# A change to a kernel

A Trainium2 kernel in raw Bass. Each change is traced through the code before it is run; then its result is given, and at the end why.

## The inputs

From the reference program:

~~~python
kernel_name = 'mk_adaln_ffn_d2_seqx_r4_0ea196'
~~~

The reference program's inputs, by name, type and shape:

~~~text
x: float32 [8, 512, 256]
itok_B_0_8: int32 [8]
itok_B_0_7: int32 [8]
L0_cond_W1: float32 [10, 256, 64]
L0_cond_b1: float32 [10, 64]
L0_cond_W2: float32 [10, 64, 256]
L0_cond_b2: float32 [10, 256]
L0_cond_gamma: float32 [10, 256]
L0_cond_beta: float32 [10, 256]
L0_ffn_W1: float32 [1024, 256]
L0_ffn_b1: float32 [1024]
L0_ffn_W2: float32 [256, 1024]
L0_ffn_b2: float32 [256]
L1_cond_weight: float32 [8, 256, 256]
L1_cond_bias: float32 [8, 256]
L1_ffn_w1: float32 [1024, 256]
L1_ffn_conv_w: float32 [1024, 1, 3]
L1_ffn_conv_b: float32 [1024]
L1_ffn_w2: float32 [256, 1024]
~~~

## The kernel

This version passes the check below. Parts that the changes do not touch are left out, as marked.

~~~python
from contextlib import ExitStack
import numpy as np
import concourse.bass as bass
from concourse import mybir
ALU = mybir.AluOpType
ACT = mybir.ActivationFunctionType
AX_X = mybir.AxisListType.X
F32 = mybir.dt.float32
F16 = mybir.dt.float16
BF16 = mybir.dt.bfloat16
I32 = mybir.dt.int32
U16 = mybir.dt.uint16
P = 128
OFFSET = 1536.0
ROUND = float(3 << 22) + 0x6600
QMAX = 127.0
INTEGER = float(3 << 22)
CODE = 128.0
UNIT = 2.0 ** -24
QEPS = 1e-5
LN_EPS = 1e-5
def build_program(nc, t):
    B, S, D = t["x"].shape
    H = t["w1a"].shape[1]
    A = t["cw1"].shape[2]
    L = t["cw1"].shape[0]
    NS = t["cwl1"].shape[0]
    KD = D // P
    KH = H // P
    TB = S // P
    PAIRS = B * TB // 2
    NW = float(H * D)
    assert TB == 4 and KD == 2 and KH == 8 and S == 512 and A == 64 and B % 2 == 0
    with ExitStack() as ctx:
        def sb(name, shape, dt=F32):
            return ctx.enter_context(nc.sbuf_tensor(name, shape, dt))
        def sem(name):
            return ctx.enter_context(nc.semaphore(name))
        def sems(name, n):
            return [sem(f"{name}{k}") for k in range(n)]
        def wait(eng, s, n):
            if isinstance(n, int) and n <= 0:
                return
            eng.wait_ge(s, n)
        psum = ctx.enter_context(nc.psum_tensor("banks", [P, 8, 512], F32))
        def bank(k, n=1):
            return psum[:, k, :] if n == 1 else psum[:, k:k + n, :]
        def bank16(k, dt):
            return psum[:, k, :].bitcast(dt)
        id32 = sb("id32", [P, P])
        id16 = sb("id16", [P, P], F16)
        idb = sb("idb", [P, P], BF16)
        ones = sb("ones", [P, P])
# ... lines 54 to 57 left out
        ids_sb = sb("ids_sb", [1, 2 * B], I32)
# ... lines 59 to 61 left out
        wsum = sb("wsum", [P, 4])
        tiny = sb("tiny", [P, 1])
        ws = sb("ws", [P, 4])
# ... lines 65 to 71 left out
        w_up0 = tern[0][:, :].rearrange("p (k h) -> p k h", k=KD)
        w_dn0 = tern[1][:, :].rearrange("p (k d) -> p k d", k=KH)
        w_up1 = tern[2][:, :].rearrange("p (k h) -> p k h", k=KD)
        w_dn1 = tern[3][:, :].rearrange("p (k d) -> p k d", k=KH)
        x2T = sb("x2T", [P, TB, KD, P])
        xT = [sb("xT", [P, KD, S]), x2T[:, :, :, :].rearrange("p a k c -> p (a k c)").rearrange("p (k s) -> p k s", k=KD)]
# ... lines 78 to 85 stand in the diff
        xx = [sb("xx", [P, 2, D]), dqb[0][:, :].rearrange("p (a d) -> p a d", a=2)]
        sums = [sb(f"sums{k}", [P, 2]) for k in range(2)]
        nmean = [sb(f"nmean{k}", [P, 2]) for k in range(2)]
        ssq = [sb(f"ssq{k}", [P, 2]) for k in range(2)]
        squares_out = [sb(f"squares{k}", [P, D], BF16)[:, :] for k in range(4)]
        vare = [sb(f"vare{k}", [P, 2]) for k in range(2)]
        rstd = [sb(f"rstd{k}", [P, 2]) for k in range(2)]
        zg = sb("zg", [P, 2, D])
# ... lines 94 to 108 left out
        r1 = [sb(f"r1_{k}", [P, H], U16) for k in range(TB)]
        q1T = [sb(f"q1T{k}", [P, KH, P], BF16) for k in range(TB)]
        b1row, b1rest = g1[1], g1[0]
# ... lines 112 to 119 stand in the diff
        s_ones = sem("s_ones")
        s_hone = sem("s_hone")
        s_raw = sems("s_raw", 4)
        s_wsum = sem("s_wsum")
        s_wtot = sem("s_wtot")
        s_wsc = sem("s_wsc")
        s_low = sem("s_low")
        s_tern = sems("s_tern", 4)
# ... lines 128 to 130 left out
        s_ldid = sem("s_ldid")
        s_ldb2 = sem("s_ldb2")
        s_ids = sem("s_ids")
        s_ldT = sems("s_ldT", 2)
# ... lines 135 to 141 stand in the diff
        s_xx = sem("s_xx")
        s_nmean = sems("s_nmean", PAIR)
        s_ssq = sem("s_ssq")
        s_vare = sem("s_vare")
        s_rstd = sem("s_rstd")
        s_zg = sem("s_zg")
        s_z = sem("s_z")
# ... lines 149 to 153 left out
        s_split = sems("s_split", 3)
        s_qc = sem("s_qc")
        s_zT = sem("s_zT")
        s_qT = sem("s_qT")
# ... lines 158 to 164 left out
        s_r1 = sems("s_r1", TB)
        s_q1T = sems("s_q1T", TB)
# ... lines 167 to 193 left out
        s2 = [sb(f"s2_{k}", [P, 1]) for k in range(2)]
        qs2 = [sb(f"qs2_{k}", [P, 1]) for k in range(2)]
        dq2 = [sb(f"dq2_{k}", [P, 1]) for k in range(TB)]
# ... lines 197 to 205 stand in the diff
        s_tabz = sem("s_tabz")
        s_ldtab = sem("s_ldtab")
        s_subj = sem("s_subj")
        s_table = sem("s_table")
        p_dq2 = sem("p_dq2")
        p_xT = sems("p_xT", 2)
        p_xTe = sems("p_xTe", 2)
        p_lin = sems("p_lin", 2)
        p_y = sems("p_y", 2)
# ... lines 215 to 218 left out
        p_ry = sems("p_ry", 2)
        p_yT = sem("p_yT")
        p_yTe = sem("p_yTe")
        p_bc = sem("p_bc")
        p_bce = sem("p_bce")
# ... lines 224 to 231 left out
        p_cT = sems("p_cT", TB)
        p_silu = sems("p_silu", TB)
        p_am2 = sem("p_am2")
        p_s2 = sem("p_s2")
        p_qs2 = sems("p_qs2", TB)
        p_r2 = sems("p_r2", TB)
        p_q2T = sems("p_q2T", TB)
        p_dn = sems("p_dn", TB)
        p_o = sems("p_o", TB)
        p_st = sems("p_st", 2)
        def item(ap, n):
            return ap[bass.ds(n, 1)].squeeze(0)
        def on(op, b, *k):
            if 0 <= b < B:
                op(b, *k)
        def later(op, b):
            if b > 0:
                on(op, b)
# ... lines 250 to 254 left out
        def pair(b, p):
            return PAIR * b + p + 1
# ... lines 257 to 267 left out
        xT_tiles = t["xT"].rearrange("(k p) (b s) -> b p k s", p=P, b=B)
# ... lines 269 to 273 left out
        def _(sp):
            sp.dma_start(ids_sb[:, 0:B], t["ids0"]).then_inc(s_ids, 16)
            def language(b):
                return sp.value_load(ids_sb[0:1, bass.ds(b, 1)], min_val=0, max_val=L - 1)
            def load_adapter_weights(b):
                par = b % 2
                wait(sp, s_hmm, b - 1)
                wait(sp, s_relu, b - 1)
                lang = language(b)
                sp.dma_start(cw1[par][:, :, :], item(cw1_all, lang)).then_inc(s_ldT[par], 16)
                sp.dma_start(cb1[par][:, :], item(t["cb1"], lang)).then_inc(s_ldcb[par], 16)
            def load_second(b):
                par = b % 2
                lang = language(b)
# ... lines 288 to 302 stand in the diff
                    .then_inc(s_raw[n], 16)
            def transpose1(b, j):
                sp.wait_ge(s_r1[j], b + 1)
                wait(sp, s_dn, tile(b - 1, j))
                sp.dma_start_transpose(q1T[j][:, :, :].bitcast(U16), r1[j][:, :]).then_inc(s_q1T[j], 16)
            def slot1(s):
                on(transpose1, s - 4, 0)
                later(load_adapter_weights, s)
# ... lines 311 to 317 stand in the diff
            def load2(b):
                par = b % 2
                if b == 0:
                    sp.wait_ge(s_ids, 32)
                subj = sp.value_load(ids_sb[0:1, bass.ds(b + B, 1)], min_val=0, max_val=NS - 1)
                wait(sp, p_lin[1], b - 1)
                sp.dma_start(wl1[par][:, :, :], item(wl_all, subj)).then_inc(p_ldw[par], 16)
            def transpose2(b, k):
                sp.wait_ge(p_r2[k], b + 1)
                if b == 0 and k < 2:
                    sp.wait_ge(s_dn, tile(B - 1, k))
                if k >= 2:
                    sp.wait_ge(p_dn[k - 2], b + 1)
                else:
                    wait(sp, p_dn[k + 2], b)
                sp.dma_start_transpose(q2T[k % 2][:, :, :], r2[k % 2][:, :]).then_inc(p_q2T[k], 16)
            def store2(b, k):
                sp.wait_ge(p_o[k], b + 1)
                sp.dma_start(out_tiles[b, k], tokens(b)[:, k, :]).then_inc(p_st[k % 2], 16)
# ... lines 337 to 346 left out
            def load_ids():
                sp.dma_start(ids_sb[:, B:2 * B], t["ids1"]).then_inc(s_ids, 16)
            def load_table():
                sp.wait_ge(s_tabz, 1)
                for r in (32, 64, 96):
                    sp.dma_start(table32[r:r + NS, :], t["bl1"]).then_inc(s_ldtab, 16)
            def load_taps():
                sp.dma_start(taps[:, :, :], t["taps"].rearrange("(k p) j -> p k j", p=P)).then_inc(s_const, 16)
                sp.dma_start(convb[:, :], t["convb"]).then_inc(s_const, 16)
            def load_first_rows():
                sp.dma_start(xT[0][:, :, :], xT_tiles[0]).then_inc(s_ldT[0], 16)
                sp.wait_ge(s_ids, 16)
            def load_first_tokens():
# ... lines 360 to 370 stand in the diff
                transpose1(6, 1); transpose1(6, 2); transpose1(6, 3); load2(2); transpose1(7, 0)
                transpose1(7, 1); transpose1(7, 2); load2(3); transpose1(7, 3); transpose2(0, 0)
            run(opening, slot1, closing, slot2)
            sp.wait_ge(p_st[0], 32 * B)
            sp.wait_ge(p_st[1], 32 * B)
        @block.scalar
        def _(act):
            act.dma_start(raw[0].rearrange("p (k h) -> p k h", k=KD),
                          t["w1a"].rearrange("(k p) h -> p k h", p=P)).then_inc(s_raw[0], 16)
            act.dma_start(id32[:, :], t["ident"]).then_inc(s_ldid, 16)
# ... lines 381 to 385 left out
            act.dma_start(b2f[:, :], t["b2a"].to_broadcast([P, D])).then_inc(s_ldb2, 16)
            act.wait_ge(s_ones, 1)
            act.activation(tiny[:, :], ones[:, 0:1], ACT.Gelu)
            def scaled_weights(n):
                act.wait_ge(s_wsc, 2 * n + 2)
                act.activation(raw[n], raw[n], ACT.Copy, scale=iws[:, n:n + 1], bias=INTEGER).then_inc(s_wround, 1)
            def ternary(n):
                act.wait_ge(s_wclip, n)
                act.activation(tern[n][:, :], raw[n], ACT.Copy, bias=-INTEGER).then_inc(s_tern[n], 1)
            def identities():
                act.wait_ge(s_ldid, 16)
                act.activation(id16[:, :], id32[:, :], ACT.Copy)
                act.activation(idb[:, :], id32[:, :], ACT.Copy).then_inc(s_ident, 1)
            def weight_sum(n):
                act.wait_ge(s_raw[n], 16)
                wait(act, s_wsum, n)
                act.activation(junk, raw[n], ACT.Abs, accum_out=wsum[:, n:n + 1]).then_inc(s_wsum, 1)
            def bias_leading():
                act.wait_ge(s_wsc, 2)
                act.wait_ge(s_ldb1, 48)
                act.activation(bias9b[:, :], b1row[:, :], ACT.Copy, scale=iws[:, 0:1]).then_inc(s_b1, 1)
                act.wait_ge(s_b1, 1)
                act.activation(b1row[:, :], b1row[:, :], ACT.Copy, scale=iws[:, 0:1]).then_inc(s_b1, 1)
            def bias_middle():
                act.wait_ge(s_b1, 3)
                act.activation(bias9b[64:P, :], b1rest[64:P, :], ACT.Copy).then_inc(s_b1, 1)
            def load_rows(b):
                par = b % 2
                wait(act, s_hmm, b - 1)
                act.dma_start(xT[par][:, :, :], xT_tiles[b]).then_inc(s_ldT[par], 16)
            def load_tokens(b):
                par = b % 2
                wait(act, s_xx, pair(b - 2, 1))
                act.dma_start(tokens(b), x_tiles[b]).then_inc(s_ldx[par], 16)
            def adapter_hidden(b):
# ... lines 421 to 428 stand in the diff
                for k in range(2):
                    ins = act.activation(squares_out[2 * p + k], xx[p][:, k, :], ACT.Square, bias=nmean[p][:, k:k + 1],
                                         accum_out=ssq[p][:, k:k + 1])
                ins.then_inc(s_ssq, 1)
            def round_z(b, p):
                act.wait_ge(s_qsz, pair(b, p))
                wait(act, s_zT, pair(b, p - 1))
                for k in range(2):
                    ins = act.activation(rz[:, k, :], z[p][:, k, :], ACT.Copy, scale=qsz[p][:, k:k + 1], bias=ROUND)
                ins.then_inc(s_rz, 1)
            def untranspose_z(b, p):
# ... lines 440 to 443 left out
                act.activation(qcT[p][:, :, :].rearrange("p a c -> p (a c)"),
                               bank16(BANK_QT, BF16)[:, 512:768], ACT.Copy).then_inc(s_qT, 1)
# ... lines 446 to 452 left out
            def round1(b, j):
                act.wait_ge(s_qs1, tile(b, j))
                wait(act, s_q1T[j], 16 * b)
                act.activation(r1[j][:, :], g1[j % 2][:, :], ACT.Copy, scale=qs1[j % 2][:, 0:1],
                               bias=CODE).then_inc(s_r1[j], 1)
# ... lines 458 to 472 left out
            def lead(b, k):
                act.wait_ge(p_xT[k], b + 1)
                wait(act, p_lin[k], b)
                act.activation(x2T[:, 2 * k:2 * k + 2, :, :].rearrange("p a k c -> p (a k c)"),
                               bank(bank_x(b)), ACT.Copy).then_inc(p_xTe[k], 1)
            def evacuate(b, k):
                act.wait_ge(p_lin[k], b + 1)
                wait(act, p_ry[k], b)
                act.activation(y[:, 2 * k:2 * k + 2, :], bank(bank_y(b)).rearrange("p (a d) -> p a d", a=2),
                               ACT.Copy).then_inc(p_y[k], 1)
            def lead_q(b):
                act.wait_ge(p_yT, b + 1)
                wait(act, p_up, KH * (b - 1))
                act.activation(yT[b % 2][:, :, :], bank16(bank_y(b), F16).rearrange("p (k s) -> p k s", k=KD),
                               ACT.Copy, bias=-OFFSET).then_inc(p_yTe, 1)
            def lead_scales(b):
                act.wait_ge(p_bc, b + 1)
                if b == 0:
                    act.wait_ge(s_zg, PAIRS)
                    act.wait_ge(s_ssq, PAIRS)
                wait(act, p_a, KH * (b - 1))
                act.activation(dqb[b % 2][:, :], bank(bank_x(b)), ACT.Copy).then_inc(p_bce, 1)
# ... lines 495 to 502 left out
            def silu(b, k):
                act.wait_ge(p_cT[k], b + 1)
                if b == 0 and k < 2:
                    act.wait_ge(s_r1[k + 2], B)
                wait(act, p_r2[(k + 2) % TB], b + 1 if k >= 2 else b)
                act.activation(g2[k % 2][:, :], bank(BANK_C, 2), ACT.Silu).then_inc(p_silu[k], 1)
            def round2(b, k):
                act.wait_ge(p_qs2[k], b + 1)
                if b == 0 and k < 2:
                    act.wait_ge(s_q1T[k], 16 * B)
# ... lines 513 to 516 left out
                act.activation(r2[k % 2][:, :], g2[k % 2][:, :], ACT.Copy, scale=qs2[k % 2][:, 0:1],
                               bias=CODE).then_inc(p_r2[k], 1)
            def slot2(s):
# ... lines 520 to 535 left out
                on(lead, s, 1)
                on(last_tap, s - 1, 3)
                on(silu, s - 2, 0)
                on(last_tap, s - 1, 4)
# ... lines 540 to 546 stand in the diff
                gelu(0, 1); untranspose_z(0, 1); squares(2, 0); ternary(1); squares(2, 1); gelu(0, 2)
                round_z(1, 0); adapter_hidden(3); load_rows(4); gelu(0, 3); untranspose_z(1, 0); weight_sum(3)
                scaled_weights(2); round_z(1, 1); load_tokens(4); gelu(1, 0); gelu(1, 1); squares(3, 0)
                squares(3, 1); untranspose_z(1, 1); adapter_hidden(4); round_z(2, 0); scaled_weights(3)
                gelu(1, 2); gelu(1, 3); untranspose_z(2, 0); round_z(2, 1); load_rows(5); ternary(2)
                load_tokens(5); gelu(2, 0); gelu(2, 1); untranspose_z(2, 1); squares(4, 0); round_z(3, 0)
                gelu(2, 2); ternary(3)
# ... lines 554 to 557 left out
                evacuate(1, 1); last_tap(0, 3); lead_scales(1); last_tap(0, 4); last_tap(0, 5); lead_q(1)
                lead(2, 0); last_tap(0, 6); last_tap(0, 7); last_tap(1, 0); evacuate(2, 0); lead(2, 1)
                last_tap(1, 1); last_tap(1, 2); last_tap(1, 3); evacuate(2, 1); last_tap(1, 4); silu(0, 0)
            run(opening, slot1, closing, slot2)
        @block.gpsimd
        def _(pool):
            pool.memset(ones[:, :], 1.0).then_inc(s_ones, 1)
            pool.memset(nhalf[:, :], -0.5).then_inc(s_ident, 1)
            pool.memset(uncode[:, :], -CODE * UNIT).then_inc(s_uncode, 1)
            pool.memset(b1row[:, :], 0.0).then_inc(s_b1z, 1)
            pool.memset(table32[:, :], 0.0).then_inc(s_tabz, 1)
            pool.memset(qc[:, :, :, :], 0.0)
            def clipped_weights(n):
# ... lines 571 to 575 left out
            def bias_table():
                pool.wait_ge(s_ldid, 16)
                pool.tensor_tensor(subjects[:, :], id32[:, 32:32 + NS], id32[:, 64:64 + NS], ALU.add).then_inc(s_subj, 1)
                pool.wait_ge(s_subj, 1)
                pool.tensor_tensor(subjects[:, :], subjects[:, :], id32[:, 96:96 + NS], ALU.add).then_inc(s_subj, 1)
# ... lines 581 to 589 left out
            def negative_mean(b, p):
                pool.wait_ge(s_xx, pair(b, p))
                wait(pool, s_ssq, pair(b - 1, p))
                wait(pool, s_zg, pair(b - 1, p))
                pool.tensor_scalar(nmean[p][:, :], sums[p][:, :], -1.0 / D, 0.0, ALU.mult, ALU.add) \
                    .then_inc(s_nmean[p], 1)
            def inverse_deviation(b, p):
                pool.wait_ge(s_ssq, pair(b, p))
                wait(pool, s_z, pair(b - 1, p))
# ... lines 599 to 602 left out
            def residual(b, p):
# ... lines 604 to 606 left out
                pool.wait_ge(s_xx, pair(b, p))
                pool.tensor_tensor(xs[:, n, :, :], xs[:, n, :, :],
                                   b2f[:, :].unsqueeze(1).to_broadcast([P, 2, D]), ALU.add).then_inc(s_xb, 1)
            def split_scales(b, p):
# ... lines 611 to 613 left out
                pool.tensor_copy(parts[0], qsz[p][:, :].unsqueeze(2).to_broadcast([P, 2, 3])).then_inc(s_split[0], 1)
# ... lines 615 to 617 left out
                pool.tensor_copy(parts[1], qsr1[:, :].unsqueeze(2).to_broadcast([P, 2, 3])).then_inc(s_split[2], 1)
                pool.wait_ge(s_split[2], pair(b, p))
                pool.tensor_tensor(parts[2], qsr1[:, :].unsqueeze(2).to_broadcast([P, 2, 3]),
                                   qc[:, :, 1:2, 1].to_broadcast([P, 2, 3]), ALU.subtract).then_inc(s_qc, 1)
            def scale_of_up1(b, p):
                if b == 0:
                    pool.wait_ge(s_wsc, 1)
                pool.wait_ge(s_sz, pair(b, p))
                wait(pool, s_gelu, tile(b - 1, 2 * p + 1))
                pool.tensor_scalar(dqz[p][:, :], sz[p], ws[:, 0:1], 0.0, ALU.mult, ALU.add).then_inc(s_dqz, 1)
# ... lines 628 to 632 left out
            def scale_of_down1(b, j):
                if b == 0:
                    pool.wait_ge(s_wsc, 3)
# ... lines 636 to 649 left out
            def round_y(b, k):
                wait(pool, p_yT, b)
                pool.wait_ge(p_qsy, b + 1)
                for j in (2 * k, 2 * k + 1):
                    ins = pool.tensor_scalar(ry[:, j, :], y[:, j, :], qsy[:, j:j + 1], ROUND, ALU.mult, ALU.add)
# ... lines 655 to 673 left out
            def tap_sum(b, q):
# ... lines 675 to 677 left out
                pool.tensor_tensor(c[:, 2 * q:2 * q + 2, :], c[:, 2 * q:2 * q + 2, :],
                                   mid[q % 2][:, :, :], ALU.add).then_inc(p_sum, 1)
            def round2(b, k):
# ... lines 681 to 685 left out
                pool.tensor_scalar(r2[k % 2][:, :], g2[k % 2][:, :], qs2[k % 2][:, 0:1], CODE,
                                   ALU.mult, ALU.add).then_inc(p_r2[k], 1)
# ... lines 688 to 751 left out
                scale_of_down(0, 0); tap_sum(1, 1); middle_tap(1, 4); middle_tap(1, 5); middle_tap(1, 6)
                middle_tap(1, 7); tap_sum(1, 2); tap_sum(1, 3)
            run(opening, slot1, closing, slot2)
        @block.vector
        def _(dve):
# ... lines 757 to 763 stand in the diff
                dve.tensor_scalar(nthr[:, n:n + 1], ws[:, n:n + 1], -0.5, None, ALU.mult)
                dve.reciprocal(iws[:, n:n + 1], ws[:, n:n + 1]).then_inc(s_wsc, 1)
            def ternary(n):
                dve.wait_ge(s_wsc, 2 * n + 2)
                dve.wait_ge(s_raw[n], 16)
                dve.tensor_scalar(lowb, raw[n], nthr[:, n:n + 1], None, ALU.is_lt).then_inc(s_low, 1)
                dve.wait_ge(s_low, n + 1)
                dve.scalar_tensor_tensor(out=tern[n][:, :], in0=raw[n], scalar=thr[:, n:n + 1],
                                         in1=lowb, op0=ALU.is_gt, op1=ALU.subtract).then_inc(s_tern[n], 1)
# ... lines 773 to 775 left out
            def add_adapted(b, p):
                dve.wait_ge(s_admm, pair(b, p))
                dve.wait_ge(s_ldx[b % 2], 16 * (b // 2 + 1))
                wait(dve, s_zg, pair(b - 1, p))
                wait(dve, s_ssq, pair(b - 1, p))
                for k in range(2):
                    ins = dve.scalar_tensor_tensor(out=xx[p][:, k, :], in0=bank(BANK_AD)[:, k * D:(k + 1) * D],
                                                   scalar=1.0, in1=xs[:, PAIR * b + p, k, :], op0=ALU.mult,
                                                   op1=ALU.add, accum_out=sums[p][:, k:k + 1])
# ... lines 785 to 795 stand in the diff
                dve.wait_ge(s_rstd, pair(b, p))
# ... lines 797 to 803 stand in the diff
                dve.tensor_reduce(amz[p], z[p][:, :, :], AX_X, ALU.max, apply_absolute_value=True) \
                    .then_inc(s_amz, 1)
            def scale_z(b, p):
                dve.wait_ge(s_amz, pair(b, p))
                wait(dve, s_dqz, pair(b - 1, p))
                dve.tensor_scalar(sz[p], amz[p], QEPS, 1.0 / QMAX, ALU.max, ALU.mult).then_inc(s_sz, 1)
# ... lines 810 to 827 left out
            def final1(b, j):
# ... lines 829 to 832 left out
                dve.scalar_tensor_tensor(out=xs[:, PAIR * b + p, k, :], in0=bank(BANK_DN)[:, k * D:(k + 1) * D],
                                         scalar=dq1[j][:, 0:1], in1=xs[:, PAIR * b + p, k, :],
                                         op0=ALU.mult, op1=ALU.add).then_inc(s_x1, 1)
# ... lines 836 to 843 left out
            def scale_y(b):
                wait(dve, p_dqy, b)
                dve.wait_ge(p_amy, b + 1)
                dve.tensor_scalar(sy, amy, QEPS, 1.0 / QMAX, ALU.max, ALU.mult).then_inc(p_sy, 1)
# ... lines 848 to 852 left out
            def dequant(b, f):
                dve.wait_ge(p_up, KH * b + f + 1)
                dve.wait_ge(p_bce, b + 1)
# ... lines 856 to 858 left out
            def first_tap(b, f):
# ... lines 860 to 862 left out
                dve.scalar_tensor_tensor(out=conv[b % 2][:, f, :], in0=apad[:, f, 0:S],
                                         scalar=taps[:, f, 0:1], in1=bank(BANK_U[(KH * b + f) % 3]),
                                         op0=ALU.mult, op1=ALU.add).then_inc(p_first, 1)
# ... lines 866 to 879 left out
            def final2(b, k):
                dve.wait_ge(p_dn[k], b + 1)
                dve.wait_ge(p_dq2, TB * b + k + 1)
                dve.scalar_tensor_tensor(out=tokens(b)[:, k, :], in0=bank(BANK_D2)[:, (k % 2) * D:(k % 2 + 1) * D],
                                         scalar=dq2[k][:, 0:1], in1=tokens(b)[:, k, :],
                                         op0=ALU.mult, op1=ALU.add).then_inc(p_o[k], 1)
# ... lines 886 to 914 left out
            def slot2(s):
# ... lines 916 to 945 left out
                on(first_tap, s, 0)
                on(first_tap, s, 1)
                on(absmax2, s - 2, 3)
                on(final2, s - 2, 0)
                on(dequant, s, 3)
            def opening():
                weight_scale(0); ternary(0); add_adapted(0, 0); centre(0, 0); add_adapted(0, 1); normalise(0, 0)
                absmax_z(0, 0); scale_z(0, 0); inverse_z(0, 0); centre(0, 1); add_adapted(1, 0); normalise(0, 1)
                weight_scale(1); add_adapted(1, 1); absmax_z(0, 1); bias_last(); scale_z(0, 1); centre(1, 0)
                normalise(1, 0); inverse_z(0, 1); centre(1, 1); absmax_z(1, 0); add_adapted(2, 0); scale_z(1, 0)
                absmax1(0, 0); inverse_z(1, 0); scale1(0, 0); absmax1(0, 1); inverse1(0, 0); add_adapted(2, 1)
                weight_scale(2); normalise(1, 1); scale1(0, 1); absmax_z(1, 1); inverse1(0, 1); centre(2, 0)
                scale_z(1, 1); absmax1(0, 2); normalise(2, 0); inverse_z(1, 1); absmax1(0, 3); scale1(0, 2)
                absmax_z(2, 0); add_adapted(3, 0); inverse1(0, 2); centre(2, 1); scale_z(2, 0); scale1(0, 3)
                add_adapted(3, 1); inverse1(0, 3); final1(0, 0); normalise(2, 1); inverse_z(2, 0); absmax1(1, 0)
                weight_scale(3); absmax1(1, 1); scale1(1, 0); final1(0, 1); inverse1(1, 0); absmax_z(2, 1)
                scale1(1, 1); centre(3, 0); final1(0, 2); inverse1(1, 1); scale_z(2, 1); normalise(3, 0)
                add_adapted(4, 0); inverse_z(2, 1); absmax_z(3, 0); absmax1(1, 2); absmax1(1, 3); scale1(1, 2)
# ... lines 964 to 984 left out
        @block.tensor
        def _(pe):
            pe.wait_ge(s_ones, 1)
# ... lines 988 to 1011 stand in the diff
                par = b % 2
                pe.wait_ge(s_relu, b + 1)
                pe.wait_ge(s_ldw2[par], 32 * (b // 2 + 1))
                wait(pe, s_xx, pair(b, p - 1))
                for k in range(2):
                    c = (2 * p + k) * P
                    ins = pe.matmul(bank(BANK_AD)[:, k * D:(k + 1) * D], hT[:, c:c + P], cw2[par][:, :],
                                    start=True, stop=True)
                ins.then_inc(s_admm, 1)
            def transpose_z(b, p):
                if b == 0:
                    pe.wait_ge(s_ident, 2)
                pe.wait_ge(s_rz, pair(b, p))
                pe.wait_ge(s_qc, pair(b, p))
                wait(pe, s_qT, pair(b, p - 1))
                r16 = rz[:, :, :].bitcast(F16)
                for k in range(2):
                    for c in range(KD):
                        pe.transpose(bank16(BANK_QT, F16)[:, (k * KD + c) * P:(k * KD + c + 1) * P],
                                     r16[:, k, 2 * c * P:2 * (c + 1) * P:2], id16[:, :])
                for k in range(2):
                    ins = pe.transpose(bank16(BANK_QT, BF16)[:, 512 + k * P:512 + (k + 1) * P],
                                       qc[:, k, :, :].rearrange("p i j -> p (i j)"), idb[:, :])
                ins.then_inc(s_zT, 1)
            def up1(b, j):
                p, k = j // 2, j % 2
                if b == 0:
                    pe.wait_ge(s_tern[0], 1)
                    pe.wait_ge(s_b1, 5)
                    pe.wait_ge(s_wsc, 4)
                pe.wait_ge(s_qT, pair(b, p))
                wait(pe, s_gelu, tile(b, j - 2))
                for m in range(2):
                    o = bank(BANK_UP + 2 * k + m)
                    for c in range(KD):
                        pe.matmul(o, qT[p][:, k, c, :], w_up0[:, c, m * 512:(m + 1) * 512], start=(c == 0), stop=False)
                    ins = pe.matmul(o, qcT[p][:, k, :], bias9b[:, m * 512:(m + 1) * 512], start=False, stop=True)
                ins.then_inc(s_up, 1)
            def down1(b, j):
                k = j % 2
                if b == 0:
                    pe.wait_ge(s_tern[1], 1)
                    pe.wait_ge(s_uncode, 1)
                    pe.wait_ge(s_colsum, 1)
                pe.wait_ge(s_q1T[j], 16 * (b + 1))
                wait(pe, s_x1, tile(b, j - 1))
                o = bank(BANK_DN)[:, k * D:(k + 1) * D]
                for c in range(KH):
                    pe.matmul(o, q1T[j][:, c, :].bitcast(F16), w_dn0[:, c, :], start=(c == 0), stop=False)
                ins = pe.matmul(o, uncode[:, :], colsum[1][:, :], start=False, stop=True)
                ins.then_inc(s_dn, 1)
            def slot1(s):
# ... lines 1064 to 1066 left out
                once(s, B, transpose_x, 0, 0)
                on(adapter_out, s, 0)
                on(down1, s - 4, 3)
                once(s, B, transpose_x, 0, 1)
                on(up1, s - 2, 0)
                on(down1, s - 3, 0)
# ... lines 1073 to 1078 stand in the diff
            def transpose_x(b, k):
# ... lines 1080 to 1089 stand in the diff
                    for j in range(KD):
                        c = (a * KD + j) * P
                        ins = pe.transpose(bank(bank_x(b))[:, c:c + P], tokens(b)[:, 2 * k + a, j * P:(j + 1) * P],
                                           id32[:, :])
                ins.then_inc(p_xT[k], 1)
            def linear(b, k):
                par = b % 2
                pe.wait_ge(p_xTe[k], b + 1)
# ... lines 1098 to 1106 stand in the diff
                if b == 0 and k == 0:
                    pe.wait_ge(s_ids, 32)
                    pe.wait_ge(s_subj, 2)
                    pe.wait_ge(s_table, 4)
                subj = pe.value_load(ids_sb[0:1, bass.ds(b + B, 1)], min_val=0, max_val=NS - 1)
                for a in range(2):
                    for j in range(KD):
                        pe.matmul(bank(bank_y(b))[:, a * D:(a + 1) * D], x2T[:, 2 * k + a, j, :],
                                        wl1[par][:, j, :], start=(j == 0), stop=False)
                    ins = pe.matmul(bank(bank_y(b))[:, a * D:(a + 1) * D],
                                    subjects[:, bass.ds(subj, 1)].to_broadcast([P, P]), table[:, :],
                                    start=False, stop=True)
                ins.then_inc(p_lin[k], 1)
            def transpose_y(b):
# ... lines 1121 to 1124 left out
                for k in range(TB):
                    for j in range(KD):
                        c = (j * TB + k) * P
                        ins = pe.transpose(bank16(bank_y(b), F16)[:, c:c + P],
                                           r16[:, k, 2 * j * P:2 * (j + 1) * P:2], id16[:, :])
                ins.then_inc(p_yT, 1)
            def spread_scales(b):
                pe.wait_ge(p_dqy, b + 1)
                pe.wait_ge(p_xTe[1], b + 1)
                for k in range(TB):
                    ins = pe.transpose(bank(bank_x(b))[:, k * P:(k + 1) * P],
                                       dqy[:, k:k + 1].to_broadcast([P, P]), id32[:, :])
                ins.then_inc(p_bc, 1)
            def up(b, f):
                if b == 0 and f == 0:
                    pe.wait_ge(s_gelu, tile(B - 1, TB - 2))
# ... lines 1141 to 1148 stand in the diff
                                    yT[b % 2][:, k, :], start=(k == 0), stop=(k == KD - 1))
                ins.then_inc(p_up, 1)
            def transpose_conv(b, k):
                if k == 0:
                    pe.wait_ge(p_sum, TB * b + TB)
                    if b == 0:
                        pe.wait_ge(s_gelu, tile(B - 1, TB - 1))
# ... lines 1156 to 1158 left out
                for f in range(KH):
                    ins = pe.transpose(bank(BANK_C + f // KT)[:, (f % KT) * P:(f % KT + 1) * P],
                                       conv[b % 2][:, f, k * P:(k + 1) * P], id32[:, :])
                ins.then_inc(p_cT[k], 1)
            def down2(b, k):
                if b == 0 and k == 0:
                    pe.wait_ge(s_x1, tile(B - 1, TB - 1))
# ... lines 1166 to 1174 left out
                ins = pe.matmul(o, uncode[:, :], colsum[3][:, :], start=False, stop=True)
                ins.then_inc(p_dn[k], 1)
            def slot2(s):
# ... lines 1178 to 1194 left out
                on(down2, s - 3, 2)
                on(transpose_conv, s - 2, 2)
                on(spread_scales, s)
# ... lines 1198 to 1210 stand in the diff
                up1(7, 1); transpose_z(7, 1); spread_scales(0); down1(6, 1); transpose_y(0); up1(7, 2)
                up1(7, 3); transpose_x(1, 0); up(0, 0); up(0, 1); up(0, 2); transpose_x(1, 1); linear(1, 0)
                down1(6, 2); linear(1, 1); up(0, 3); up(0, 4); up(0, 5); down1(6, 3); spread_scales(1)
                down1(7, 0); transpose_y(1); up(0, 6); transpose_x(2, 0); up(0, 7); up(1, 0); linear(2, 0)
                transpose_x(2, 1); up(1, 1); up(1, 2); up(1, 3); down1(7, 1); linear(2, 1); up(1, 4)
                transpose_conv(0, 0); up(1, 5); up(1, 6); transpose_conv(0, 1); down1(7, 2); spread_scales(2)
                up(1, 7); transpose_conv(0, 2); down1(7, 3); transpose_y(2)
            run(opening, slot1, closing, slot2)
def kernel(x, itok_B_0_8, itok_B_0_7, L0_cond_W1, L0_cond_b1, L0_cond_W2, L0_cond_b2, L0_cond_gamma,
# ... lines 1220 to 1226 left out
    B, S, D = x.shape
# ... lines 1228 to 1258 left out
~~~

## The check

Each version is built for the chip and then run in the instruction-level simulator with its race detector on. The run must end, and the outputs must be finite and agree with the reference within bounds. A version can fail by a data race, a semaphore race, a deadlock, NaN or inf, wrong values, a read of memory that it has not written, or a refusal by the build. The simulator fills memory that was never written with NaN and refuses most reads of bytes that still belong to an earlier tile. The race detector takes semaphore waits and drains, with what follows from them, as order. Queue order serves between TensorE's matmuls and transposes, except in the row-tile case below; on another engine it does not order a compute instruction's write after an earlier compute instruction's read, whatever the distance. It also counts as data races, when nothing orders them, two engines on one PSUM bank and 32-partition quadrant, reads included; two matmuls from different row tiles of one tiling mode into one bank and quadrant; and two Pool instructions in which different Q7 cores both read or both write the same 16 partitions, the cores being counted from each operand's start partition. A wait on an engine's compute instruction covers its earlier compute instructions. Most reads of SBUF or PSUM bytes last written under another tensor's name are refused, padding included.

## Change 1, to the kernel above

~~~diff
--- before.py
+++ after.py
@@ -78,8 +78,8 @@
         cw1 = [sb(f"cw1_{k}", [P, KD, A]) for k in range(2)]
         cb1 = [sb(f"cb1_{k}", [A, 1]) for k in range(2)]
         cw2 = [sb(f"cw2_{k}", [A + 1, D]) for k in range(2)]
-        gam = [sb(f"gam{k}", [P, D]) for k in range(2)]
-        bet = [sb(f"bet{k}", [P, D]) for k in range(2)]
+        affine = sb("affine", [L, 2, D])
+        affineT = sb("affineT", [P, L, 2 * KD])
         dqb = [sb(f"dqb{k}", [P, S]) for k in range(2)]
         mid_all = [sb(f"mid{k}", [P, 2 * S + 1]) for k in range(2)]
         hT = sb("hT", [A + 1, S])
@@ -112,8 +112,11 @@
         xs = sb("xs", [P, PAIRS, 2, D])
         lowb = mid_all[0][:, 0:H].bitcast(BF16)
         junk = mid_all[1][:, 0:H].bitcast(BF16)
-        BANK_AD, BANK_DN, BANK_QT, BANK_UP, BANK_IN = 0, 1, 2, 3, 7
-        BANK_TOTAL = [BANK_UP + 3, BANK_UP + 3, BANK_IN, BANK_IN]
+        BANK_AD, BANK_DN, BANK_QT, BANK_UP, BANK_GB = 0, 1, 2, 3, 7
+        totals = bank(BANK_QT)[:, 384:388]
+        columns = bank(BANK_GB)[:, 0:2 * KD * L].rearrange("p (l c) -> p l c", l=L)
+        gam = bank(BANK_GB)[:, 0:D]
+        bet = bank(BANK_GB)[:, D:2 * D]
         PAIR = TB // 2
         s_const = sem("s_const")
         s_ident = sem("s_ident")
@@ -135,7 +138,10 @@
         s_ldcb = sems("s_ldcb", 2)
         s_ldw2 = sems("s_ldw2", 2)
         s_ldx = sems("s_ldx", 2)
-        s_ldgb = sems("s_ldgb", 2)
+        s_ldgb = sem("s_ldgb")
+        s_gbc = sem("s_gbc")
+        s_gbT = sem("s_gbT")
+        s_gb = sem("s_gb")
         s_hmm = sem("s_hmm")
         s_relu = sem("s_relu")
         s_admm = sem("s_admm")
@@ -197,9 +203,9 @@
         mid = [mid_all[k][:, 1:2 * S + 1].rearrange("p (r s) -> p r s", r=2) for k in range(2)]
         BANK_C, BANK_D2 = 5, 1
         def bank_x(b):
-            return BANK_IN if b == 0 else 0
+            return 0
         def bank_y(b):
-            return BANK_AD if b == 0 else 2
+            return BANK_GB if b == 0 else 2
         BANK_U = [3, 4, 7]
         KT = KH // 2
         p_ldw = sems("p_ldw", 2)
@@ -288,15 +294,9 @@
                 wait(sp, s_admm, pair(b - 2, 1))
                 sp.dma_start(cw2[par][0:A, :], item(t["cw2"], lang)).then_inc(s_ldw2[par], 16)
                 sp.dma_start(cw2[par][A:A + 1, :], t["cb2"][bass.ds(lang, 1), :]).then_inc(s_ldw2[par], 16)
-            def load_norm(b):
-                par = b % 2
-                lang = language(b)
-                wait(sp, s_zg, pair(b - 2, 1))
-                wait(sp, s_z, pair(b - 2, 1))
-                sp.dma_start(gam[par][:, :], t["gamma"][bass.ds(lang, 1), :].to_broadcast([P, D])) \
-                    .then_inc(s_ldgb[par], 16)
-                sp.dma_start(bet[par][:, :], t["beta"][bass.ds(lang, 1), :].to_broadcast([P, D])) \
-                    .then_inc(s_ldgb[par], 16)
+            def load_affine():
+                sp.dma_start(affine[:, 0, :], t["gamma"]).then_inc(s_ldgb, 16)
+                sp.dma_start(affine[:, 1, :], t["beta"]).then_inc(s_ldgb, 16)
             def load_weights(n):
                 sp.dma_start(raw[n].rearrange("p (k h) -> p k h", k=[KD, KH][n % 2]),
                              t[["w1a", "w2a", "w1b", "w2b"][n]].rearrange("(k p) h -> p k h", p=P)) \
@@ -311,7 +311,6 @@
                 on(transpose1, s - 4, 1)
                 later(load_second, s)
                 on(transpose1, s - 4, 2)
-                later(load_norm, s - 1)
                 once(s, B, load2, 0)
                 on(transpose1, s - 4, 3)
                 once(s, B, load2, 1)
@@ -360,11 +359,11 @@
                 sp.dma_start(tokens(0), x_tiles[0]).then_inc(s_ldx[0], 16)
             load_first_rows()
             def opening():
-                load_adapter_weights(0); load_second(0); load_first_tokens(); load_norm(0)
+                load_adapter_weights(0); load_second(0); load_first_tokens(); load_affine()
                 load_adapter_weights(1); load_weights(1); load_second(1); load_weights(2)
-                load_adapter_weights(2); load_norm(1); load_taps(); load_second(2); load_second(3)
-                load_adapter_weights(3); load_norm(2); load_weights(3); load_adapter_weights(4); load_second(4)
-                load_table(); transpose1(0, 0); transpose1(0, 1); transpose1(0, 2); load_norm(3); load_ids()
+                load_adapter_weights(2); load_taps(); load_second(2); load_second(3)
+                load_adapter_weights(3); load_weights(3); load_adapter_weights(4); load_second(4)
+                load_table(); transpose1(0, 0); transpose1(0, 1); transpose1(0, 2); load_ids()
                 transpose1(0, 3)
             def closing():
                 transpose1(5, 0); transpose1(5, 1); transpose1(5, 2); transpose1(5, 3); transpose1(6, 0)
@@ -421,8 +420,11 @@
                 act.wait_ge(s_hmm, b + 1)
                 act.wait_ge(s_ldcb[b % 2], 16 * (b // 2 + 1))
                 wait(act, s_admm, pair(b - 1, 1))
-                act.activation(hT[0:A, :], bank(BANK_IN)[0:A, :], ACT.Relu, bias=cb1[b % 2][:, 0:1]) \
+                act.activation(hT[0:A, :], bank(BANK_AD)[0:A, :], ACT.Relu, bias=cb1[b % 2][:, 0:1]) \
                     .then_inc(s_relu, 1)
+            def affine_columns():
+                act.wait_ge(s_gbc, 1)
+                act.activation(affineT[:, :, :], columns, ACT.Copy).then_inc(s_gbT, 1)
             def squares(b, p):
                 act.wait_ge(s_nmean[p], b + 1)
                 wait(act, s_rstd, pair(b - 1, p))
@@ -540,7 +542,7 @@
                 on(evacuate, s, 1)
                 on(round2, s - 3, 3)
             def opening():
-                weight_sum(0); load_rows(1); bias_leading(); adapter_hidden(0); load_tokens(1); bias_middle()
+                weight_sum(0); load_rows(1); bias_leading(); adapter_hidden(0); load_tokens(1); affine_columns(); bias_middle()
                 identities(); load_rows(2); squares(0, 0); load_tokens(2); squares(0, 1); adapter_hidden(1)
                 weight_sum(1); load_rows(3); round_z(0, 0); weight_sum(2); untranspose_z(0, 0); squares(1, 0)
                 squares(1, 1); adapter_hidden(2); scaled_weights(1); round_z(0, 1); gelu(0, 0); load_tokens(3)
@@ -757,7 +759,7 @@
             dve.memset(hT[A:A + 1, :], 1.0).then_inc(s_hone, 1)
             def weight_scale(n):
                 dve.wait_ge(s_wtot, n + 1)
-                dve.tensor_scalar(ws[:, n:n + 1], psum[:, BANK_TOTAL[n], n:n + 1], 1.0 / NW, QEPS, ALU.mult, ALU.max) \
+                dve.tensor_scalar(ws[:, n:n + 1], totals[:, n:n + 1], 1.0 / NW, QEPS, ALU.mult, ALU.max) \
                     .then_inc(s_wsc, 1)
                 dve.wait_ge(s_wsc, 2 * n + 1)
                 dve.tensor_scalar(thr[:, n:n + 1], ws[:, n:n + 1], 0.5, None, ALU.mult)
@@ -785,11 +787,11 @@
                 ins.then_inc(s_xx, 1)
             def centre(b, p):
                 dve.wait_ge(s_nmean[p], b + 1)
-                dve.wait_ge(s_ldgb[b % 2], 32 * (b // 2 + 1))
+                dve.wait_ge(s_gb, b + 1)
                 wait(dve, s_z, pair(b, p - 1))
                 for k in range(2):
                     ins = dve.scalar_tensor_tensor(out=zg[:, k, :], in0=xx[p][:, k, :], scalar=nmean[p][:, k:k + 1],
-                                                   in1=gam[b % 2][:, :], op0=ALU.add, op1=ALU.mult)
+                                                   in1=gam, op0=ALU.add, op1=ALU.mult)
                 ins.then_inc(s_zg, 1)
             def normalise(b, p):
                 dve.wait_ge(s_zg, pair(b, p))
@@ -797,7 +799,7 @@
                 wait(dve, s_rz, pair(b - 1, p))
                 for k in range(2):
                     ins = dve.scalar_tensor_tensor(out=z[p][:, k, :], in0=zg[:, k, :], scalar=rstd[p][:, k:k + 1],
-                                                   in1=bet[b % 2][:, :], op0=ALU.mult, op1=ALU.add)
+                                                   in1=bet, op0=ALU.mult, op1=ALU.add)
                 ins.then_inc(s_z, 1)
             def absmax_z(b, p):
                 dve.wait_ge(s_z, pair(b, p))
@@ -988,24 +990,33 @@
             pe.wait_ge(s_hone, 1)
             for _ in range(14):
                 pe.matmul(bank(BANK_UP + 3)[:, 0:P], ones[:, :], ones[:, :], start=True, stop=True)
-            batches, totals = [], []
             def weight_total(n):
                 pe.wait_ge(s_wsum, n + 1)
-                wait(pe, s_wsc, 2 * n - 1)
-                if n >= 2:
-                    wait(pe, s_relu, len(batches))
-                    totals.append(n)
-                pe.matmul(psum[:, BANK_TOTAL[n], n:n + 1], ones[:, :], wsum[:, n:n + 1], start=True, stop=True) \
+                pe.matmul(totals[:, n:n + 1], ones[:, :], wsum[:, n:n + 1], start=True, stop=True) \
                     .then_inc(s_wtot, 1)
+            def affine_columns():
+                pe.wait_ge(s_ldgb, 32)
+                pe.wait_ge(s_ldid, 16)
+                for c in range(2 * KD):
+                    ins = pe.transpose(columns[:, :, c], affine[:, c // KD, (c % KD) * P:(c % KD + 1) * P],
+                                       id32[0:L, 0:L])
+                ins.then_inc(s_gbc, 1)
+            def affine_rows(b):
+                if b == 0:
+                    pe.wait_ge(s_ids, 16)
+                pe.wait_ge(s_gbT, 1)
+                wait(pe, s_z, pair(b - 1, 1))
+                lang = pe.value_load(ids_sb[0:1, bass.ds(b, 1)], min_val=0, max_val=L - 1)
+                for c in range(2 * KD):
+                    ins = pe.transpose(bank(BANK_GB)[:, c * P:(c + 1) * P],
+                                       affineT[:, bass.ds(lang, 1), c].to_broadcast([P, P]), id32[:, :])
+                ins.then_inc(s_gb, 1)
             def adapter_in(b):
                 par = b % 2
                 pe.wait_ge(s_ldT[par], 32 * (b // 2 + 1))
-                wait(pe, s_relu, b)
-                if totals:
-                    pe.wait_ge(s_wsc, 2 * totals[-1] + 1)
-                batches.append(b)
+                wait(pe, s_xx, pair(b - 1, 1))
                 for k in range(KD):
-                    ins = pe.matmul(bank(BANK_IN)[0:A, :], cw1[par][:, k, :], xT[par][:, k, :],
+                    ins = pe.matmul(bank(BANK_AD)[0:A, :], cw1[par][:, k, :], xT[par][:, k, :],
                                     start=(k == 0), stop=(k == KD - 1))
                 ins.then_inc(s_hmm, 1)
             def adapter_out(b, p):
@@ -1073,6 +1084,7 @@
                 on(transpose_z, s - 2, 1)
                 on(adapter_out, s, 1)
                 on(up1, s - 2, 1)
+                on(affine_rows, s)
                 on(down1, s - 3, 1)
                 on(up1, s - 2, 2)
                 on(down1, s - 3, 2)
@@ -1080,10 +1092,9 @@
                 pe.wait_ge(s_x1, tile(b, 2 * k + 1))
                 if k == 0:
                     if b == 0:
-                        pe.wait_ge(s_relu, B)
+                        pe.wait_ge(s_xx, PAIRS)
                     else:
                         pe.wait_ge(p_bce, b)
-                        pe.wait_ge(p_yTe, 1)
                 else:
                     pe.wait_ge(p_xTe[0], b + 1)
                 for a in range(2):
@@ -1098,9 +1109,10 @@
                 pe.wait_ge(p_ldw[par], 16 * (b // 2 + 1))
                 if k == 0:
                     if b == 0:
-                        pe.wait_ge(s_xx, PAIRS)
+                        pe.wait_ge(s_z, PAIRS)
+                    elif b == 1:
+                        pe.wait_ge(s_qT, PAIRS)
                     else:
-                        pe.wait_ge(s_qT, PAIRS)
                         pe.wait_ge(p_yTe, b)
                 else:
                     pe.wait_ge(p_y[0], b + 1)
@@ -1141,8 +1153,6 @@
                     pe.wait_ge(s_tern[2], 1)
                 pe.wait_ge(p_yTe, b + 1)
                 g = KH * b + f
-                if g == 2:
-                    pe.wait_ge(p_bce, 1)
                 wait(pe, p_first, g - 2)
                 for k in range(KD):
                     ins = pe.matmul(bank(BANK_U[g % 3]), w_up1[:, k, f * P:(f + 1) * P],
@@ -1198,13 +1208,13 @@
                 on(transpose_y, s)
                 on(down2, s - 3, 3)
             def opening():
-                weight_total(0); adapter_in(0); adapter_out(0, 0); adapter_out(0, 1); adapter_in(1)
-                adapter_out(1, 0); weight_total(1); adapter_out(1, 1); transpose_z(0, 0); adapter_in(2)
-                up1(0, 0); adapter_out(2, 0); up1(0, 1); transpose_z(0, 1); adapter_out(2, 1); weight_total(2)
+                weight_total(0); adapter_in(0); affine_columns(); adapter_out(0, 0); affine_rows(0); adapter_out(0, 1); adapter_in(1)
+                adapter_out(1, 0); weight_total(1); adapter_out(1, 1); affine_rows(1); transpose_z(0, 0); adapter_in(2)
+                up1(0, 0); adapter_out(2, 0); up1(0, 1); transpose_z(0, 1); adapter_out(2, 1); affine_rows(2); weight_total(2)
                 up1(0, 2); adapter_in(3); up1(0, 3); transpose_z(1, 0); adapter_out(3, 0); up1(1, 0)
-                adapter_out(3, 1); down1(0, 0); up1(1, 1); down1(0, 1); weight_total(3); transpose_z(1, 1)
+                adapter_out(3, 1); affine_rows(3); down1(0, 0); up1(1, 1); down1(0, 1); weight_total(3); transpose_z(1, 1)
                 adapter_in(4); down1(0, 2); up1(1, 2); adapter_out(4, 0); up1(1, 3); transpose_z(2, 0)
-                down1(0, 3); adapter_out(4, 1); up1(2, 0); up1(2, 1); transpose_z(2, 1); down1(1, 0)
+                down1(0, 3); adapter_out(4, 1); affine_rows(4); up1(2, 0); up1(2, 1); transpose_z(2, 1); down1(1, 0)
                 down1(1, 1); up1(2, 2); down1(1, 2)
             def closing():
                 linear(0, 0); transpose_z(7, 0); down1(5, 3); up1(6, 3); linear(0, 1); down1(6, 0); up1(7, 0)
~~~

### Trace

1. The diff in order.
 - SBUF: gam/bet pairs become `affine` [L,2,D] and `affineT` [P,L,4].
 - PSUM names: BANK_IN goes and BANK_GB = 7 arrives. `totals` is bank 2, fp32 columns 384:388. `columns`, `gam` and `bet` lie in bank 7.
 - Semaphores: `s_ldgb` becomes single; `s_gbc`, `s_gbT`, `s_gb` are new.
 - bank_x is always 0; bank_y(0) is 7.
 - SP: load_norm goes and load_affine arrives, in the opening and in slot1.
 - ACT: adapter_hidden reads bank 0; affine_columns is added after load_tokens(1).
 - DVE: weight_scale reads `totals`; centre waits `s_gb`; centre and normalise take in1 from bank 7.
 - PE: weight_total loses its `s_wsc` and `s_relu` waits; affine_columns and affine_rows are added; adapter_in goes to bank 0 behind `s_xx`.
 - PE second phase: waits of transpose_x, linear and up change.
 - PE opening and slot1 place the new calls.

2. Loading and transposing the affine rows. `load_affine` raises `s_ldgb` twice by 16, and PE's affine_columns waits 32, the full count. `id32` is covered by `s_ldid` 16. Four fp32 transposes of [L,128] with `id32[0:L, 0:L]` write [128,L] into `columns[:, :, c]`, c = 0..3. ACT copies all 4L columns after `s_gbc` 1 and raises `s_gbT`. Every affineT byte is written before affine_rows reads it. The bank 7 overwrite by affine_rows(0) follows `s_gbT` 1, so the ACT read is over. This closes.

3. Operands. `affineT[:, bass.ds(lang, 1), c]` is [P,1], broadcast to [P,P], the form `subjects` already has in linear. The transpose puts gamma chunks at c = 0,1 (columns 0:256) and beta at c = 2,3 (256:512), matching `gam` and `bet`. centre takes xx from SBUF and gam from PSUM, normalise zg from SBUF and bet from PSUM; the Trainium skill permits a VectorE instruction one PSUM tensor input. This closes.

4. Bank 0 sharing by adapter_in and adapter_out. adapter_in(1) waits `s_xx` >= pair(0,1) = 2, so DVE has read both halves for batch 0. adapter_out(1,0) waits `s_relu` 2, so ACT has read the hidden bank. adapter_out(1,1) waits `s_xx` 3. No two engines meet there.

5. Does `totals` overlap transpose_z's bytes? The F16 outputs take 512 two-byte slots, bytes 0..1023; the BF16 outputs take slots 512:768, bytes 1024..1535. Column 384 starts at byte 1536. The bytes are disjoint, but the bank is shared, and the check counts engines per bank and quadrant. weight_scale(1) on DVE waits `s_wtot` 2 and reads bank 2. On PE, transpose_z(0,0) follows weight_total(1), adapter_out(1,1) and affine_rows(1). Its nearest DVE waits are `s_xx` 3 and `s_z` 2, from add_adapted(1,0) and normalise(0,1), both ahead of weight_scale(1). `s_rz` 1 comes from round_z(0,0) on ACT, in front of scaled_weights(1). What remains is `s_qc`, on Pool, whose opening and split_scales waits are partly left out. The printed lines give no order, so a bank race is plausible, resting partly on unseen lines.

6. Now affine_rows inside PE's in-order stream: `wait(pe, s_z, pair(b - 1, 1))`, with pair(b,p) = 2b+p+1. b = 0 asks for pair(-1,1) = 0 and skips the wait. b = 1 asks for 2. b = 2 asks for 4. b = 4 asks for 8. `s_z` rises by one per normalise; DVE issues (0,0), (0,1), (1,0), (1,1), so the value 4 belongs to normalise(1,1).

7. First trips. affine_rows(0) needs `s_gbT`; ACT's affine_columns comes after adapter_hidden(0), which needs adapter_in(0), already issued. PE's affine_columns also precedes adapter_out(0,0). No cycle. affine_rows(1) needs normalise(0,1). Ahead of that on DVE stands add_adapted(1,0), needing `s_admm` 3 from adapter_out(1,0), which PE issues earlier. Its `s_rstd` 2 follows squares(0,1), which ACT issues before adapter_hidden(1). No cycle there in the printed lines either.

8. Middle trip, b = 2. PE's opening reads `adapter_out(2, 1); affine_rows(2); weight_total(2)`. So weight_total(2) cannot issue until `s_z` is 4. DVE's opening, which this change does not reorder, reads `add_adapted(2, 1)` and then `weight_scale(2); normalise(1, 1)`. Does weight_scale(2) depend on weight_total(2)? Its first line is `dve.wait_ge(s_wtot, n + 1)`, thus 3. `s_wtot` rises only in weight_total, once per call: weight_total(0) and (1) make 2, and the third is weight_total(2).

9. The cycle closes: PE holds at affine_rows(2) for `s_z` 4; that needs normalise(1,1) on DVE; DVE holds at weight_scale(2) for `s_wtot` 3; that needs weight_total(2), behind affine_rows(2) on PE. Could `s_z` reach 4 otherwise? The printed increments are only in normalise, and DVE's earlier calls give (0,0), (0,1), (1,0): 3. Could PE pull weight_total(2) forward? The Trainium skill grants TensorE only a pull-ahead of weight loads, with matmuls in program order, and a sequencer wait stands in front. The cycle has no exit.

10. Former behaviour as a cross-check: without affine_rows(2), weight_total(2) was reachable directly after adapter_out(2,1), so DVE's order was harmless. The new wait alone makes the circle. weight_total(3) against affine_rows(3) has the safe order: affine_rows(3) asks for 6, normalise(2,1), and DVE issues that before weight_scale(3).

11. Second-phase waits, briefly. transpose_x(0,0) waits `s_xx` PAIRS for bank 0. linear(0,0) waits `s_z` PAIRS for bank 7. up's first use of bank 7 waits `p_yTe` 1, after the ACT read of bank_y(0). linear(1,0) moves to bank 2 behind `s_qT` PAIRS. These close, but lie beyond the stop.

12. Weighing. The circle between affine_rows(2) and weight_scale(2) is met on every schedule and rests wholly on printed lines. The bank 2 meeting of weight_scale(1) and transpose_z(0,0) would come earlier in time and might be reported instead, but its order depends partly on unseen Pool lines. The forecast is that PE and DVE stop in the opening, each waiting on the other.

Verdict before the run: it deadlocks (chance of passing: 3 in 100).

### Result

The version was refused by the build.

~~~text
AssertionError: a register-held lhsT / LDWEIGHTS address is not supported with float32 operands
  line 1228, in _: run(opening, slot1, closing, slot2)
  line 267, in run: opening()
  line 1211, in opening: weight_total(0); adapter_in(0); affine_columns(); adapter_out(0, 0); affine_rows(0); adapter_out(0, 1); adapter_in(1)
  line 1011, in affine_rows: ins = pe.transpose(bank(BANK_GB)[:, c * P:(c + 1) * P],
~~~

## Trying a fix

The message refuses a float32 stationary operand at a register-held address. `affine_rows` passes `affineT[:, bass.ds(lang, 1), c]`, float32 by default, as the transposed, hence stationary, operand. Step 3 compared its form with `subjects`, whose type line is left out. The register can sit in the moving operand: chunk c goes on partition c of `affine`, and a fixed `id32` column selects it. Columns and ACT copy then fall away.

Waiting behind: `affine_rows(2)` precedes `weight_total(2)` (step 9); `affine_rows(3)` precedes `down1(0, 0)`, which `final1(0, 0)`, ahead of `normalise(2, 1)`, likely awaits; `affine_rows(4)` moves to its `slot1` place. In bank 2, `transpose_z(0, 0)` and `transpose_z(1, 1)` lack waits for `weight_scale(1)` and `weight_scale(3)`, and `weight_total(2)` lacks one for `untranspose_z(0, 1)`.

~~~diff
--- before.py
+++ after.py
@@ -79,6 +79,5 @@
         cb1 = [sb(f"cb1_{k}", [A, 1]) for k in range(2)]
         cw2 = [sb(f"cw2_{k}", [A + 1, D]) for k in range(2)]
-        affine = sb("affine", [L, 2, D])
-        affineT = sb("affineT", [P, L, 2 * KD])
+        affine = sb("affine", [2 * KD, L, P])
         dqb = [sb(f"dqb{k}", [P, S]) for k in range(2)]
         mid_all = [sb(f"mid{k}", [P, 2 * S + 1]) for k in range(2)]
@@ -115,5 +114,4 @@
         BANK_AD, BANK_DN, BANK_QT, BANK_UP, BANK_GB = 0, 1, 2, 3, 7
         totals = bank(BANK_QT)[:, 384:388]
-        columns = bank(BANK_GB)[:, 0:2 * KD * L].rearrange("p (l c) -> p l c", l=L)
         gam = bank(BANK_GB)[:, 0:D]
         bet = bank(BANK_GB)[:, D:2 * D]
@@ -140,6 +138,4 @@
         s_ldx = sems("s_ldx", 2)
         s_ldgb = sem("s_ldgb")
-        s_gbc = sem("s_gbc")
-        s_gbT = sem("s_gbT")
         s_gb = sem("s_gb")
         s_hmm = sem("s_hmm")
@@ -296,6 +292,6 @@
                 sp.dma_start(cw2[par][A:A + 1, :], t["cb2"][bass.ds(lang, 1), :]).then_inc(s_ldw2[par], 16)
             def load_affine():
-                sp.dma_start(affine[:, 0, :], t["gamma"]).then_inc(s_ldgb, 16)
-                sp.dma_start(affine[:, 1, :], t["beta"]).then_inc(s_ldgb, 16)
+                sp.dma_start(affine[0:KD, :, :], t["gamma"].rearrange("l (k j) -> k l j", j=P)).then_inc(s_ldgb, 16)
+                sp.dma_start(affine[KD:2 * KD, :, :], t["beta"].rearrange("l (k j) -> k l j", j=P)).then_inc(s_ldgb, 16)
             def load_weights(n):
                 sp.dma_start(raw[n].rearrange("p (k h) -> p k h", k=[KD, KH][n % 2]),
@@ -423,7 +419,4 @@
                 act.activation(hT[0:A, :], bank(BANK_AD)[0:A, :], ACT.Relu, bias=cb1[b % 2][:, 0:1]) \
                     .then_inc(s_relu, 1)
-            def affine_columns():
-                act.wait_ge(s_gbc, 1)
-                act.activation(affineT[:, :, :], columns, ACT.Copy).then_inc(s_gbT, 1)
             def squares(b, p):
                 act.wait_ge(s_nmean[p], b + 1)
@@ -543,5 +536,5 @@
                 on(round2, s - 3, 3)
             def opening():
-                weight_sum(0); load_rows(1); bias_leading(); adapter_hidden(0); load_tokens(1); affine_columns(); bias_middle()
+                weight_sum(0); load_rows(1); bias_leading(); adapter_hidden(0); load_tokens(1); bias_middle()
                 identities(); load_rows(2); squares(0, 0); load_tokens(2); squares(0, 1); adapter_hidden(1)
                 weight_sum(1); load_rows(3); round_z(0, 0); weight_sum(2); untranspose_z(0, 0); squares(1, 0)
@@ -993,22 +986,19 @@
             def weight_total(n):
                 pe.wait_ge(s_wsum, n + 1)
+                if n == 2:
+                    pe.wait_ge(s_qT, pair(0, 1))
                 pe.matmul(totals[:, n:n + 1], ones[:, :], wsum[:, n:n + 1], start=True, stop=True) \
                     .then_inc(s_wtot, 1)
-            def affine_columns():
-                pe.wait_ge(s_ldgb, 32)
-                pe.wait_ge(s_ldid, 16)
-                for c in range(2 * KD):
-                    ins = pe.transpose(columns[:, :, c], affine[:, c // KD, (c % KD) * P:(c % KD + 1) * P],
-                                       id32[0:L, 0:L])
-                ins.then_inc(s_gbc, 1)
             def affine_rows(b):
                 if b == 0:
                     pe.wait_ge(s_ids, 16)
-                pe.wait_ge(s_gbT, 1)
+                    pe.wait_ge(s_ldgb, 32)
+                    pe.wait_ge(s_ldid, 16)
                 wait(pe, s_z, pair(b - 1, 1))
                 lang = pe.value_load(ids_sb[0:1, bass.ds(b, 1)], min_val=0, max_val=L - 1)
                 for c in range(2 * KD):
-                    ins = pe.transpose(bank(BANK_GB)[:, c * P:(c + 1) * P],
-                                       affineT[:, bass.ds(lang, 1), c].to_broadcast([P, P]), id32[:, :])
+                    ins = pe.matmul(bank(BANK_GB)[:, c * P:(c + 1) * P],
+                                    id32[0:2 * KD, c:c + 1].to_broadcast([2 * KD, P]),
+                                    affine[:, bass.ds(lang, 1), :].squeeze(1), start=True, stop=True)
                 ins.then_inc(s_gb, 1)
             def adapter_in(b):
@@ -1033,4 +1023,6 @@
                 if b == 0:
                     pe.wait_ge(s_ident, 2)
+                if b < 2:
+                    pe.wait_ge(s_wsc, 3 + 4 * b * p)
                 pe.wait_ge(s_rz, pair(b, p))
                 pe.wait_ge(s_qc, pair(b, p))
@@ -1209,11 +1201,11 @@
                 on(down2, s - 3, 3)
             def opening():
-                weight_total(0); adapter_in(0); affine_columns(); adapter_out(0, 0); affine_rows(0); adapter_out(0, 1); adapter_in(1)
+                weight_total(0); adapter_in(0); adapter_out(0, 0); affine_rows(0); adapter_out(0, 1); adapter_in(1)
                 adapter_out(1, 0); weight_total(1); adapter_out(1, 1); affine_rows(1); transpose_z(0, 0); adapter_in(2)
-                up1(0, 0); adapter_out(2, 0); up1(0, 1); transpose_z(0, 1); adapter_out(2, 1); affine_rows(2); weight_total(2)
+                up1(0, 0); adapter_out(2, 0); up1(0, 1); transpose_z(0, 1); adapter_out(2, 1); weight_total(2); affine_rows(2)
                 up1(0, 2); adapter_in(3); up1(0, 3); transpose_z(1, 0); adapter_out(3, 0); up1(1, 0)
-                adapter_out(3, 1); affine_rows(3); down1(0, 0); up1(1, 1); down1(0, 1); weight_total(3); transpose_z(1, 1)
+                adapter_out(3, 1); down1(0, 0); up1(1, 1); affine_rows(3); down1(0, 1); weight_total(3); transpose_z(1, 1)
                 adapter_in(4); down1(0, 2); up1(1, 2); adapter_out(4, 0); up1(1, 3); transpose_z(2, 0)
-                down1(0, 3); adapter_out(4, 1); affine_rows(4); up1(2, 0); up1(2, 1); transpose_z(2, 1); down1(1, 0)
+                down1(0, 3); adapter_out(4, 1); up1(2, 0); up1(2, 1); transpose_z(2, 1); down1(1, 0); affine_rows(4)
                 down1(1, 1); up1(2, 2); down1(1, 2)
             def closing():
~~~

The stationary operand now has a fixed address, and each output row is one chunk times one plus zeros. `affine` takes 512 L bytes per partition, against 4096 for the old pairs. The new waits point at work that the printed orders can reach: `weight_scale(1)`, `weight_scale(3)` and `untranspose_z(0, 1)`. The main risks are the unseen DVE orders around `normalise(3, 1)` and in `slot1`, and a register-held float32 moving operand. Passing is somewhat more likely than not. Chance of passing: 62 in 100.

The patched version deadlocked.

~~~text
DeadlockException: Deadlock detected!
simulate(): machine quiescent with 10 timeline(s) still parked — deadlock:
  Core 0: DVE waits for PE, PE waits for DVE.
  Core 0: DVE is stuck at I-3118 (EventSemaphore, just before kernel.py:828): s_dn (Sem169) is 9 and must be >= 10. PE I-4974 (Matmult, kernel.py:1064) would add 1, but comes 17 instructions after I-4946, where PE is stuck; 22 more instructions would add to it.
  Core 0: PE is stuck at I-4946 (TensorLoad, kernel.py:998): s_z (Sem142) is 9 and must be >= 10. DVE I-3124 (TensorScalarPtr, kernel.py:794) would add 1, but comes 4 instructions after I-3118, where DVE is stuck; 6 more instructions would add to it.
[cut]
~~~

### A second try, on top of the first

The run shows the refusal gone and the opening passed; a deadlock of the same family, hidden behind the refusal, now shows in `slot1`, which the first patch had left alone. PE waits for `s_z` 10, which is `pair(4, 1)`, asked for by `affine_rows(5)` in slot 5; `s_z` stands at 9. DVE waits for `s_dn` 10. With four tiles to a batch that is tile (2, 1), raised by `down1(2, 1)`, and `slot1` issues it directly after `affine_rows(5)`. The `s_z` increment, from `normalise(4, 1)`, comes four instructions behind DVE's wait, likely in `final1(2, 1)`. Each engine therefore needs what the other holds back. The repair puts `affine_rows` just behind `on(down1, s - 3, 1)`, the first place where that increment becomes reachable.

~~~diff
--- before.py
+++ after.py
@@ -1077,6 +1077,6 @@
                 on(adapter_out, s, 1)
                 on(up1, s - 2, 1)
+                on(down1, s - 3, 1)
                 on(affine_rows, s)
-                on(down1, s - 3, 1)
                 on(up1, s - 2, 2)
                 on(down1, s - 3, 2)
~~~

`down1(2, 1)` itself needs the `s_x1` of tile (2, 0), raised ahead of DVE's stop, so DVE gets `s_dn` 10 and reaches `normalise(4, 1)`; slots 6 and 7 repeat this. `centre(5, 0)` comes later on DVE, since it waits for that `s_z`, so the later `s_gb` starves nothing before it. `linear(0, 0)` still follows `down1(5, 1)`. What remains open is a race or stop in the second phase, not yet reached, so passing is likely but not sure. Chance of passing: 76 in 100.

The patched version passed the check.

The run confirms that the static stationary operand builds, the moving operand takes the register, and the new `slot1` order runs; the patched version was not run on a chip. It cures both faults. It gives up the transposed copy and its ACT stage, not the resident rows. The bank 2 waits and the moves of `affine_rows(3)` and `affine_rows(4)` were not tested alone; the moves rested partly on unseen DVE lines.

## Why change 1 failed

The build's rule decides: a float32 stationary operand may not take its address from a register. The Trainium skill's page on TensorE gives a transpose as `out = in.T @ identity`, so the data is the stationary side. Before the change, `load_norm` used the language register only to address DRAM in a DMA, and PE read no gamma or beta.

The second fault's rule: an engine that runs in order must not wait for a count whose producer stands behind another engine's wait for a later instruction of the first.

On a chip. The build refuses this version, so no program exists and nothing reaches a chip.

The trace in hindsight. Step 3 went wrong. It closed the operand as "the form `subjects` already has in linear", comparing shape and index but not dtype. The dtype of `subjects` is not printed, so the likeness proved nothing. Step 1 also misread a hunk: `load_affine` is added to SP's opening only, and in `slot1` `load_norm` is just removed.

The cycle of steps 8 and 9 stands in the printed order but was not run: the build stopped first, so step 12's forecast of a stop in the run was wrong. The patched version has `weight_total(2)` ahead of `affine_rows(2)`.

Step 10's order of `affine_rows(3)` against `weight_total(3)` holds, but it looked no further. DVE issues `final1(0, 0)` before `normalise(2, 1)`, and `final1` reads BANK_DN, which `down1(0, 0)` fills after `affine_rows(3)` on PE: likely a second cycle, not run.

The trace did not follow `affine_rows` into `slot1`, where the first try's run met a real cycle with `down1(s - 3, 1)`; the failing version has the same order there.

The bank 2 race of step 5 stays plausible and was not run. The patched version keeps `totals` in bank 2 and adds waits on `s_wsc` and `s_qT`.

To carry over. When a change indexes the stationary operand of a TensorE matmul or transpose with a register, check that operand's dtype, since the build refuses float32 there; a similar use elsewhere in the kernel supports it only if its dtype is known to match. When a change adds a wait to an engine's stream, follow that wait through the steady slots as well as the opening.
